# A change to a kernel

A Trainium2 kernel in Tile. Each change is traced through the code before it is run; then its result is given, and at the end why.

## The kernel

This version passes the check below. Parts that the changes do not touch are left out, as marked.

~~~python
import math
from contextlib import ExitStack
import concourse.bass as bass
import concourse.tile as tile
from concourse import mybir
from concourse._compat import with_exitstack
from concourse.masks import make_identity
F32 = mybir.dt.float32
F32R = mybir.dt.float32r
BF16 = mybir.dt.bfloat16
AF = mybir.ActivationFunctionType
ALU = mybir.AluOpType
AX = mybir.AxisListType
P = 128
NHEADS = 16
DK = 8
NG = 4
HR = 32
NPC = 3
HV = 32
GROUPS = (3, 4, 4, 3, 2)
SPG = max(GROUPS)
BIG = 3.0e38
LEAD = 20
LN_EPS = 1e-5
DEN_MIN = 1e-9
# ... lines 27 to 45 left out
):
    nc = tc.nc
    B, L, D = x.shape
    E, F = w1T.shape[1], w1T.shape[2]
    NT = L // P
    NFC = F // P
    SCALE = 1.0 / math.sqrt(DK)
    assert D == P and L == 512 and NT == 4
    const = ctx.enter_context(tc.tile_pool(name="const", bufs=1))
    work = ctx.enter_context(tc.tile_pool(name="work", bufs=2))
    small = ctx.enter_context(tc.tile_pool(name="small", bufs=2))
    ps = ctx.enter_context(tc.tile_pool(name="ps", bufs=1, space=bass.MemoryType.PSUM))
    group = ctx.enter_context(tc.tile_pool(name="group", bufs=3))
    dram = ctx.enter_context(tc.tile_pool(name="dram", bufs=2, space=bass.MemoryType.DRAM))
    banks = ps.tile([P, 8, 512], F32, name="banks")
    SCORES, MAXIMA, HIDDEN, ELSE, AV = 0, 2, 4, 6, 7
# ... lines 62 to 65 left out
    def age(*ks):
        return min(dealt[0] - freed[k] if k in freed else -1 for k in ks)
    def take(k):
        del freed[k]
        return k
    def release(*ks):
        for k in ks:
            assert k not in freed
            freed[k] = dealt[0]
    def take_pair(home):
        if shared[0] and (home != HIDDEN or AV in freed):
            home = max((SCORES, MAXIMA, HIDDEN), key=lambda k: age(k, k + 1))
        k = home
        return take(k), take(k + 1)
    def pair(ks):
        return banks[:, ks[0] : ks[1] + 1, :]
    def one(dtype=F32):
        def worth(k):
            return age(k, k ^ 1) - 800 if k < ELSE else min(age(k), 800)
        k = max((k for k in sorted(freed) if shared[0] or k >= ELSE), key=worth)
        held.append(take(k))
        bank = banks[:, k, :]
        return bank if dtype == F32 else bank.bitcast(dtype)
    def mm(out, lhsT, rhs, start=True, stop=True):
        nc.tensor.matmul(out, lhsT, rhs, start=start, stop=stop)
        dealt[0] += 2 * rhs.shape[-1]
    class Counted:
        ISSUE = 150
        walked = 0
        def __getattr__(self, name):
            op = getattr(nc.vector, name)
            def counted(*args, **kwargs):
                wide = max(a[:].free_size() for a in args if hasattr(a, "shape"))
                self.walked += wide + self.ISSUE
                return op(*args, **kwargs)
            return counted
    dve = Counted()
    def turned(out, src, identity):
        nc.tensor.transpose(out, src, identity)
        dealt[0] += P
    ident = const.tile([P, P], F32, name="ident")
    make_identity(nc, ident)
    xts = {}
    def load_x(b):
        xt = work.tile([P, NT, D], F32, tag="xt", name=f"xt{b}", bufs=3)
        nc.sync.dma_start(xt, x[b].rearrange("(p t) d -> p t d", t=NT))
        xts[b] = xt
    load_x(0)
    dense = const.tile([P, 4, D], F32, name="dense")
    for i, w in enumerate((wqT, wkT, wvT, woT)):
        nc.sync.dma_start(dense[:, i, :], w)
    gate = const.tile([P, E], F32, name="gate")
    nc.sync.dma_start(gate, gateT)
    bvb = const.tile([P, D], F32, name="bvb")
    nc.sync.dma_start(bvb, bv.partition_broadcast(P))
    bob = const.tile([P, D], F32, name="bob")
    nc.sync.dma_start(bob, bo.partition_broadcast(P))
    bqk = const.tile([P, 2], F32, name="bqk")
    for i, bias in enumerate((bq, bk)):
        nc.sync.dma_start(bqk[:, i : i + 1], bias.rearrange("(d o) -> d o", o=1))
    NOPS = 3
    qts, kts, mts = [], [], []
    for i in range(NOPS):
        qts.append(const.tile([P, 2, L], F32R, name=f"qt{i}"))
        kts.append(const.tile([P, 2, L], F32R, name=f"kt{i}"))
        mts.append(const.tile([P, 2, L], BF16, name=f"mt{i}"))
    ones_b = const.tile([P, P], BF16, name="ones_b")
    nc.gpsimd.memset(ones_b, 1.0)
    ident_b = const.tile([P, P], BF16, name="ident_b")
    dve.tensor_copy(ident_b, ident)
    keymask = const.tile([P, 1], F32, name="keymask")
# ... lines 137 to 139 left out
    for i in range(2):
        va = const.tile([P, NT, NHEADS, HV], F32, name=f"vaug{i}")
# ... lines 142 to 147 left out
    revidx = const.tile([P, E], F32, name="revidx")
    for e in range(E):
        dve.memset(revidx[:, e : e + 1], float(E - e))
    mhalf = const.tile([P, NT], F32, name="mhalf")
    dve.memset(mhalf, -0.5)
    WROW = 2 * F + NFC * D
    wcat = dram.tile([E * P, WROW], F32, name="wcat")
    def concat_weights():
        rows = wcat.rearrange("(e p) c -> p e c", p=P)
        nc.sync.dma_start(rows[:, :, 0:F], w1T)
        nc.sync.dma_start(rows[:, :, F : 2 * F], w3T)
        nc.sync.dma_start(rows[:, :, 2 * F : WROW], w2T.rearrange("p e c d -> p e (c d)"))
    def tiles_of(cap):
        return 2 * cap // P + E - 1
    CAP = SPG * L
    JT = CAP // P
    KT = tiles_of(CAP)
    before = const.tile([P, P], F32, name="before")
    nc.gpsimd.memset(before, 1.0)
    nc.gpsimd.affine_select(
        before, before, pattern=[[1, P]], compare_op=ALU.is_gt, fill=0.0, base=0,
        channel_multiplier=-1,
    )
    zeros = const.tile([P, 512], F32, name="zeros")
    nc.gpsimd.memset(zeros, 0.0)
    ones = const.tile([P, P], F32, name="ones")
    nc.gpsimd.memset(ones, 1.0)
    ones8 = const.tile([P, E], F32, name="ones8")
    dve.memset(ones8, 1.0)
    zero8 = const.tile([P, E], F32, name="zero8")
    dve.memset(zero8, 0.0)
    edge = const.tile([P, JT], F32, name="edge")
    for j in range(JT):
        dve.memset(edge[:, j : j + 1], float(j * P))
    kidx = const.tile([P, KT], F32, name="kidx")
    for k in range(KT):
        dve.memset(kidx[:, k : k + 1], float(k))
    pidx_i = const.tile([P, 1], mybir.dt.int32, name="pidx_i")
    nc.gpsimd.iota(pidx_i, pattern=[[0, 1]], base=0, channel_multiplier=1)
    pidx = const.tile([P, 1], F32, name="pidx")
    dve.tensor_copy(pidx, pidx_i)
    def transposed(dst, src_tiles):
        for t, s in enumerate(src_tiles):
            turned(dst[:, t * P : (t + 1) * P], s, ident)
    def layernorm(dst, z, tag):
        st = small.tile([P, NT, 6], F32, tag="lnst", name=f"lnst{tag}")
        mv = small.tile([P, NT, 2], F32, tag="lnmv", name=f"lnmv{tag}")
        for t in range(NT):
            dve.bn_stats(st[:, t, :], z[:, t, :])
            if t % 2 == 1:
                yield None
        for t in range(NT):
            dve.bn_aggr(mv[:, t, :], st[:, t, :])
        rs = small.tile([P, NT], F32, tag="lnrs", name=f"lnrs{tag}")
        dve.tensor_scalar_add(rs, mv[:, :, 1], LN_EPS)
        nc.gpsimd.tensor_tensor(rs, rs, mhalf, ALU.pow)
        yield REST
        yield None
        off = small.tile([P, NT], F32, tag="lnoff", name=f"lnoff{tag}")
        dve.scalar_tensor_tensor(off, mv[:, :, 0], -1.0, rs, ALU.mult, ALU.mult)
        for t in range(NT):
            nc.scalar.activation(
                dst[:, t, :], z[:, t, :], AF.Identity, bias=off[:, t : t + 1],
                scale=rs[:, t : t + 1],
            )
    ONE = "one"
    PAIR = "pair"
    TURN = "turn"
    NOW = "now"
    POOL = "pool"
    REST = "rest"
    SCORE = 680
    qkrows, xTs, vas, xbs, nms, oTs = {}, {}, {}, {}, {}, {}
    def project(b):
        xt = xts[b]
        yield ONE
        pt = one()
        transposed(pt, [xt[:, t, :] for t in range(NT)])
        xT = work.tile([P, L], F32, tag="xT", name=f"xT{b}", bufs=3)
        nc.scalar.copy(xT, pt)
        xTs[b] = xT
        qkrows[b] = [
            dram.tile([NHEADS, HR, L], F32, tag=f"{n}row", name=f"{n}row{b}") for n in "qk"
        ]
        for i, rows in enumerate(qkrows[b]):
# ... lines 233 to 235 left out
            hi = work.tile([P, L], F32R, tag=f"hi{i}", name=f"hi{i}_{b}", bufs=1)
            nc.scalar.activation(hi, qk, AF.Identity, bias=bqk[:, i : i + 1])
            lo = work.tile([P, L], F32R, tag=f"lo{i}", name=f"lo{i}_{b}", bufs=1)
# ... lines 239 to 243 left out
    def values(b):
        yield ONE
        xt, xT = xts.pop(b), xTs.pop(b)
        xb = work.tile([P, NT, D], F32, tag="xb", name=f"xb{b}", bufs=3)
# ... lines 248 to 265 left out
    def operands(b, half):
        return tuple(o[(2 * b + half) % NOPS] for o in (qts, kts, mts))
    def load_operands(b, half):
        for o, rows in zip(operands(b, half), qkrows[b]):
            nc.sync.dma_start(
                o.bitcast(F32),
                rows[8 * half : 8 * half + 8, :, :].rearrange("(s j) r l -> (j r) s l", j=4),
            )
    def maxima(b, n):
        half, s, t, m = n // 16, n // 8 % 2, n // 2 % 4, 1 - n % 2
        qt, kt, _ = operands(b, half)
        if n % 16 == 0:
            nms[b, half] = small.tile([P, NT, 2, 4], F32, tag="nm", name=f"nm{b}_{half}")
        ks = take_pair(MAXIMA)
        pm = pair(ks)
        for u in range(2):
            at = slice(HR * (2 * m + u), HR * (2 * m + u + 1))
            nc.tensor.matmul(
                pm[:, u, :], qt[at, s, t * P : (t + 1) * P], kt[at, s, :], start=True, stop=True
            )
        dealt[0] += SCORE // 2
        return ks, nms[b, half][:, t, s, 2 * m : 2 * m + 2]
    def reduce_maxima(ks, nm):
        dve.tensor_reduce(nm, pair(ks), AX.X, ALU.max, negate=True)
        release(*ks)
    def put_maxima(b, half):
        yield NOW
        nm = nms.pop((b, half)).rearrange("p t s j -> p t j s")
        pc = small.tile([P, NT, 4, NPC, 2], BF16, tag="pc", name=f"pc{b}_{half}")
        for r in range(NPC):
            dve.tensor_copy(pc[:, :, :, r, :], nm)
            if r < NPC - 1:
                rest = small.tile([P, NT, 4, 2], F32, tag="rest", name=f"rest{b}_{half}_{r}")
                dve.tensor_tensor(rest, nm, pc[:, :, :, r, :], ALU.subtract)
                nm = rest
        yield ONE
        n = 8 * NPC
        pm = one(BF16)
        for t in range(NT):
            turned(
                pm[0:n, t * P : (t + 1) * P],
                pc[:, t, :, :, :].rearrange("p j r s -> p (j r s)"), ident_b,
            )
        mT = work.tile([n, L], BF16, tag="mT", name=f"mT{b}_{half}", bufs=1)
        nc.scalar.copy(mT, pm[0:n, 0:L])
        mt = operands(b, half)[2]
        for j in range(4):
            nc.sync.dma_start(
                mt[HR * j : HR * j + NPC, :, :], mT[2 * NPC * j : 2 * NPC * (j + 1), :]
            )
# ... lines 316 to 321 left out
        for first in (True, False):
# ... lines 323 to 338 left out
    def exponentials(b, n, ks):
        ex = work.tile([P, 2, L], F32, tag="ex", name=f"ex{b}_{n}", bufs=4)
        nc.scalar.activation(ex, pair(ks), AF.Exp, scale=SCALE)
        release(*ks)
        exs[b, n] = ex
    def weighted(b, n):
# ... lines 345 to 352 left out
        if c == NT - 1:
            oT = work.tile([P, L], F32, tag="oT", name=f"oT{b}_{g}", bufs=5)
            nc.scalar.copy(oT, av)
            oTs[b, g] = oT
    def after_attention(b, grp):
        at = work.tile([P, NT, D], F32, tag="at", name=f"at{b}", bufs=1)
        aw = work.tile([P, NT, NHEADS, 18], F32, tag="aw", name=f"aw{b}", bufs=1)
        for t in range(NT):
            yield ONE
            po = one()
            transposed(po, [oTs[b, g][:, t * P : (t + 1) * P] for g in range(NG)])
            nc.scalar.copy(aw[:, t, :, :], po.rearrange("p (h r) -> p h r", r=HV)[:, :, 0:18])
        yield None
        n = NT * NHEADS
        heads = aw.rearrange("p t h r -> p (t h) r")
        dve.scalar_tensor_tensor(
            heads[:, :, 17], heads[:, :, 16], DEN_MIN, heads[:, :, 17], ALU.mult, ALU.max
        )
        den = small.tile([P, n, 2], F32, tag="den", name=f"den{b}")
        dve.reciprocal(den, heads[:, :, 16:18])
        yield None
        both = work.tile([P, n, 2, DK], F32, tag="both", name=f"both{b}", bufs=1)
        dve.tensor_tensor(
            both,
            heads[:, :, 0:16].rearrange("p h (s d) -> p h s d", d=DK),
            den.unsqueeze(3).to_broadcast([P, n, 2, DK]),
            ALU.mult,
        )
        nc.gpsimd.tensor_tensor(
            at.rearrange("p t (h d) -> p (t h) d", d=DK), both[:, :, 0, :], both[:, :, 1, :], ALU.add
        )
        yield None
        yield ONE
        pa = one()
        transposed(pa, [at[:, t, :] for t in range(NT)])
        aT = work.tile([P, L], F32, tag="aT", name=f"aT{b}", bufs=1)
        nc.scalar.copy(aT, pa)
        yield ONE
        pa = one()
        for t in range(NT):
            mm(pa[:, t * D : (t + 1) * D], aT[:, t * P : (t + 1) * P], dense[:, 3, :])
        z = work.tile([P, NT, D], F32, tag="z", name=f"z{b}")
        dve.tensor_tensor(
            z, pa.rearrange("p (t d) -> p t d", d=D), xbs.pop(b), ALU.add
        )
        yield None
        x1 = work.tile([P, NT, D], F32, tag="x1", name=f"x1_{b}")
        yield from layernorm(x1, z, f"a{b}")
        nc.sync.dma_start(grp.x1[b - grp.first], x1.rearrange("p t d -> p (t d)"))
        yield ONE
        px = one()
        transposed(px, [x1[:, t, :] for t in range(NT)])
        x1T = work.tile([P, L], F32, tag="x1T", name=f"x1T{b}", bufs=1)
        nc.scalar.copy(x1T, px)
        yield from route(b, x1, x1T, grp)
        if b == grp.first + grp.size - 1:
            yield None
            yield from plan(grp)
            ready.append(grp)
    class Group:
        def __init__(self, g):
            self.g, self.size, self.first = g, GROUPS[g], sum(GROUPS[:g])
            self.cap = self.size * L
            self.tiles = tiles_of(self.cap)
            self.puts = f"puts{g}"
            self.xg = xgs[g % 2][0 : E * self.cap, :]
            self.yg = dram.tile([KT * P, D], F32, tag="yg", name=f"yg{g}")[0 : self.tiles * P, :]
            self.x1 = dram.tile([SPG, P, NT * D], F32, tag="x1d", name=f"x1d{g}", bufs=3)
            self.wts = group.tile([P, SPG, 2, NT], F32, tag="wts", name=f"wts{g}")
            self.rank = group.tile([P, SPG, 2, NT], F32, tag="rk", name=f"rk{g}")
            self.oh = group.tile([P, SPG, 2 * NT, E], F32, tag="oh", name=f"oh{g}")
            self.count = zero8
            self.last = False
    xgs = []
    for i in range(2):
        xgs.append(dram.tile([E * CAP, D], F32, name=f"xg{i}", bufs=1))
    CLEARS = 8
    def clear(i, part):
        rows = E * CAP // CLEARS
        wide = rows * D // P
        nc.sync.dma_start(
            xgs[i][part * rows : (part + 1) * rows, :]
            .rearrange("(p r) d -> p (r d)", p=P).rearrange("p (n c) -> p n c", c=512),
            zeros.unsqueeze(1).to_broadcast([P, wide // 512, 512]),
        )
    def route(b, x1, x1T, grp):
        i = b - grp.first
        yield ONE
        pg = one()
        for t in range(NT):
            mm(pg[:, t * E : (t + 1) * E], x1T[:, t * P : (t + 1) * P], gate)
        lg = small.tile([P, 2, NT, E], F32, tag="lg", name=f"lg{b}")
        nc.scalar.copy(lg[:, 0, :, :], pg[:, 0 : NT * E].rearrange("p (t e) -> p t e", e=E))
        mx = small.tile([P, 2, NT], F32, tag="mx", name=f"mx{b}")
        oh = grp.oh[:, i, :, :].rearrange("p (s t) e -> p s t e", s=2)
        ix = small.tile([P, 2, NT], F32, tag="ix", name=f"ix{b}")
        wide = [P, NT, E]
        for s in range(2):
            yield None
            if s == 1:
                dve.scalar_tensor_tensor(
                    lg[:, 1, :, :], oh[:, 0, :, :], -BIG, lg[:, 0, :, :], ALU.mult, ALU.add
                )
            dve.tensor_reduce(mx[:, s, :], lg[:, s, :, :], AX.X, ALU.max)
            eq = small.tile(wide, F32, tag="eq", name=f"eq{b}_{s}")
            dve.tensor_tensor(
                eq, lg[:, s, :, :], mx[:, s, :].unsqueeze(2).to_broadcast(wide), ALU.is_equal
            )
            dve.tensor_tensor(eq, eq, revidx.unsqueeze(1).to_broadcast(wide), ALU.mult)
            dve.tensor_reduce(ix[:, s, :], eq, AX.X, ALU.max)
            dve.tensor_tensor(
                oh[:, s, :, :], eq, ix[:, s, :].unsqueeze(2).to_broadcast(wide), ALU.is_equal
            )
        yield None
        ab = small.tile(wide, F32, tag="ab", name=f"ab{b}")
        dve.scalar_tensor_tensor(
            ab, lg[:, 0, :, :], -1.0, lg[:, 0, :, :], ALU.mult, ALU.max
        )
        fac = small.tile([P, 2, NT, E], F32, tag="fac", name=f"fac{b}")
        for s in range(2):
            dve.tensor_tensor(
                fac[:, s, :, :], ab, mx[:, s, :].unsqueeze(2).to_broadcast(wide), ALU.max
            )
        yield None
        dif = small.tile([P, 2 * NT, E], F32, tag="dif", name=f"dif{b}")
        dve.tensor_tensor(
            dif,
            mx.rearrange("p s t -> p (s t)").unsqueeze(2).to_broadcast([P, 2 * NT, E]),
            lg.rearrange("p s t e -> p (s t) e"),
            ALU.subtract,
        )
        keep = small.tile([P, 2 * NT, E], F32, tag="keep", name=f"keep{b}")
# ... lines 485 to 487 left out
        ez = small.tile([P, 2 * NT, E], F32, tag="ez", name=f"ez{b}")
# ... lines 489 to 491 left out
        sm = small.tile([P, 2 * NT], F32, tag="sm", name=f"sm{b}")
# ... lines 493 to 501 left out
        sel = small.tile(wide, F32, tag="sel", name=f"sel{b}")
# ... lines 503 to 509 left out
        pre = small.tile([P, 2, NT, E], F32, tag="pre", name=f"pre{b}")
        nc.scalar.copy(pre, pk[:, 0 : 2 * n].rearrange("p (s t e) -> p s t e", s=2, e=E))
        yield None
        rank = small.tile([P, NT + 1, E], F32, tag="rank", name=f"rank{b}")
        dve.tensor_copy(rank[:, 0, :], grp.count)
        for t in range(NT):
            dve.tensor_tensor(
                rank[:, t + 1, :], rank[:, t, :], pre[:, 1, t, :], ALU.add
            )
        grp.count = rank[:, NT, :]
        full = small.tile(wide, F32, tag="full", name=f"full{b}")
        dve.tensor_tensor(
            full, rank[:, 0:NT, :], pre[:, 0, :, :], ALU.add
        )
        yield None
        own = small.tile([P, 2, NT, E], F32, tag="own", name=f"own{b}")
        for s in range(2):
            dve.tensor_tensor(own[:, s, :, :], oh[:, s, :, :], full, ALU.mult)
        dve.tensor_reduce(grp.rank[:, i, :, :], own, AX.X, ALU.add)
        slot = small.tile([P, 2, NT], F32, tag="slot", name=f"slot{b}")
        dve.tensor_scalar(
            slot, ix, -float(grp.cap), float(E * grp.cap), ALU.mult, ALU.add
        )
        sloti = small.tile([P, 2, NT], mybir.dt.int32, tag="sloti", name=f"sloti{b}")
        dve.tensor_tensor(sloti, slot, grp.rank[:, i, :, :], ALU.add)
        for t in range(NT):
            for s in range(2):
                yield POOL
                put = nc.gpsimd.indirect_dma_start(
                    out=grp.xg, out_offset=bass.IndirectOffsetOnAxis(ap=sloti[:, s, t : t + 1], axis=0),
                    in_=x1[:, t, :], in_offset=None,
                    bounds_check=E * grp.cap - 1, oob_is_err=True,
                )
                tc.declare_no_dep(put.ins, group=grp.puts, reason="rows of different tokens")
                tc.add_to_no_dep_group(grp.puts, put.ins)
    def plan(grp):
        g, I32 = grp.g, mybir.dt.int32
        JT, KT = grp.cap // P, grp.tiles
        full = small.tile([P, E, JT], F32, tag="pl_full", name=f"pl_full{g}")
# ... lines 549 to 552 left out
        num = small.tile([P, E], F32, tag="pl_num", name=f"pl_num{g}")
        dve.tensor_reduce(num, full, AX.X, ALU.add)
        end = small.tile([P, E], F32, tag="pl_end", name=f"pl_end{g}")
        dve.tensor_tensor_scan(end, ones8, num, 0.0, ALU.mult, ALU.add)
        yield None
        past = small.tile([P, KT, E], F32, tag="pl_past", name=f"pl_past{g}")
        wide = [P, KT, E]
        dve.tensor_tensor(
            past, kidx[:, 0:KT].unsqueeze(2).to_broadcast(wide), end.unsqueeze(1).to_broadcast(wide), ALU.is_ge
        )
        ek = small.tile([P, KT], F32, tag="pl_ek", name=f"pl_ek{g}")
        dve.tensor_reduce(ek, past, AX.X, ALU.add)
        dve.tensor_tensor(past, past, num.unsqueeze(1).to_broadcast(wide), ALU.mult)
        jk = small.tile([P, KT], F32, tag="pl_jk", name=f"pl_jk{g}")
        dve.tensor_reduce(jk, past, AX.X, ALU.add)
        dve.tensor_tensor(jk, kidx[:, 0:KT], jk, ALU.subtract)
        yield None
        dve.tensor_scalar_min(ek, ek, float(E - 1))
        dve.tensor_scalar_min(jk, jk, float(JT - 1))
        grp.rows = group.tile([P, 2 * KT], I32, tag="rows", name=f"rows{g}")
        rows = grp.rows.rearrange("p (k s) -> p k s", s=2)
        dve.tensor_scalar_mul(rows[:, :, 0], ek, float(P))
        dve.tensor_scalar_mul(jk, jk, float(P))
        dve.scalar_tensor_tensor(rows[:, :, 1], ek, float(grp.cap), jk, ALU.mult, ALU.add)
        first = small.tile([P, E], F32, tag="pl_first", name=f"pl_first{g}")
        dve.tensor_tensor(first, end, num, ALU.subtract)
        dve.tensor_scalar_mul(first, first, float(P))
        n = grp.size * 2 * NT
        yield None
        base = small.tile([P, n, E], F32, tag="pl_base", name=f"pl_base{g}")
        dve.tensor_tensor(
            base, grp.oh[:, 0 : grp.size, :, :].rearrange("p i q e -> p (i q) e"),
            first.unsqueeze(1).to_broadcast([P, n, E]), ALU.mult,
        )
        back = small.tile([P, n], F32, tag="pl_back", name=f"pl_back{g}")
        dve.tensor_reduce(back, base, AX.X, ALU.add)
        grp.yrow = group.tile([P, SPG, 2, NT], I32, tag="yrow", name=f"yrow{g}")
        dve.tensor_tensor(
            grp.yrow[:, 0 : grp.size, :, :].rearrange("p i s t -> p (i s t)"), back,
            grp.rank[:, 0 : grp.size, :, :].rearrange("p i s t -> p (i s t)"), ALU.add,
        )
    FETCHES = 4
    def fetch(grp, k):
        g = grp.g
        ws = work.tile([P, WROW], F32, tag="ws", name=f"ws{g}_{k}", bufs=6)
        if k % FETCHES == 0:
            why = "plan() clamps both"
            n = min(2 * FETCHES, 2 * (grp.tiles - k))
            _, at = nc.values_load_multi_w_load_instructions(
                grp.rows[0:1, 2 * k : 2 * k + n], engines=[mybir.EngineType.SP], min_val=0,
                max_val=E * CAP, skip_runtime_bounds_check_because=why,
            )
            grp.at = [
                nc.s_assert_within(
                    r, 0, (E * grp.cap - P) if i % 2 else (E - 1) * P,
                    skip_runtime_bounds_check_because=why,
                )
                for i, r in enumerate(at)
            ]
        wat, xat = grp.at[k % FETCHES * 2 : k % FETCHES * 2 + 2]
        nc.sync.dma_start(ws, wcat[bass.ds(wat, P), :])
        xs = work.tile([P, D], F32, tag="xs", name=f"xs{g}_{k}", bufs=3)
        nc.sync.dma_start(xs, grp.xg[bass.ds(xat, P), :])
        return ws, xs
    def experts(grp):
        g, KT = grp.g, grp.tiles
        got, xsTs, hTs = {}, {}, {}
        def up(k, s, ks):
            for c in range(NFC):
                if c == NFC // 2:
                    yield None
                f = s * F + c * P
                mm(banks[:, ks[s], c * P : (c + 1) * P], got[k][0][:, f : f + P], xsTs[k])
        def activate(k, ks):
            th = work.tile([P, 512], F32, tag="th", name=f"th{g}_{k}", bufs=2)
            nc.scalar.activation(th, banks[:, ks[0], :], AF.Tanh, scale=0.5)
            hT = work.tile([P, 512], F32, tag="hT", name=f"hT{g}_{k}", bufs=3)
            def before():
                dve.scalar_tensor_tensor(th, th, 1.0, banks[:, ks[0], :], ALU.add, ALU.mult)
                release(ks[0])
            def beside():
                dve.tensor_tensor(hT, th, banks[:, ks[1], :], ALU.mult)
                release(ks[1])
                hTs[k] = hT
            late.append(before)
            return beside
        def down_and_turn(j, k):
            pt = one()
            yx = work.tile([P, 2, D], F32, tag="yx", name=f"yx{g}_{k}", bufs=4)
            lo, hi = 0 if j >= 0 else 1, 2 if k < KT else 1
            if k < KT:
                turned(pt[:, D : 2 * D], got[k][1], ident)
                xsTs[k] = yx[:, 1, :]
            if j >= 0:
                while j not in hTs:
                    late.pop(0)()
                ws, hT = got.pop(j)[0], hTs.pop(j)
                for c in range(NFC):
                    mm(
                        pt[:, 0:D], hT[:, c * P : (c + 1) * P],
                        ws[:, 2 * F + c * D : 2 * F + (c + 1) * D],
                        start=(c == 0), stop=(c == NFC - 1),
                    )
            nc.scalar.copy(
                yx[:, lo:hi, :], pt[:, lo * D : hi * D].rearrange("p (s d) -> p s d", d=D)
            )
            if j >= 0:
                nc.sync.dma_start(grp.yg[j * P : (j + 1) * P, :], yx[:, 0, :])
        for k in range(AHEAD):
            got[k] = fetch(grp, k)
        for _ in range(WAIT):
            yield TURN
        yield ONE
        down_and_turn(-1, 0)
        for k in range(KT + 2):
            grp.last = k >= KT - 1
            if k < KT:
                yield PAIR
                ks = take_pair(HIDDEN)
                yield from up(k, 0, ks)
                beside = activate(k, ks)
            if k > 1 or k + 1 < KT:
                yield ONE
                down_and_turn(k - 2, k + 1)
            if k < KT:
                yield None
                yield from up(k, 1, ks)
                late.append(beside)
                if k + AHEAD < KT:
                    got[k + AHEAD] = fetch(grp, k + AHEAD)
    def finish(grp, i):
        b = grp.first + i
        yt = work.tile([P, 2, NT, D], F32, tag="yt", name=f"yt{b}", bufs=1)
        for t in range(NT):
            for s in range(2):
                yield POOL
                nc.gpsimd.indirect_dma_start(
                    out=yt[:, s, t, :], out_offset=None, in_=grp.yg,
                    in_offset=bass.IndirectOffsetOnAxis(ap=grp.yrow[:, i, s, t : t + 1], axis=0),
                    bounds_check=grp.tiles * P - 1, oob_is_err=True,
                )
        for _ in range(spare[0]):
            yield REST
        xr = work.tile([P, NT, D], F32, tag="xr", name=f"xr{b}", bufs=1)
        nc.sync.dma_start(xr.rearrange("p t d -> p (t d)"), grp.x1[i])
        z = work.tile([P, NT, D], F32, tag="z", name=f"z2_{b}")
        for t in range(NT):
            w = grp.wts[:, i, :, t : t + 1]
            dve.scalar_tensor_tensor(
                z[:, t, :], yt[:, 0, t, :], w[:, 0, :], xr[:, t, :], ALU.mult, ALU.add
            )
            dve.scalar_tensor_tensor(
                z[:, t, :], yt[:, 1, t, :], w[:, 1, :], z[:, t, :], ALU.mult, ALU.add
            )
            if t % 2 == 1:
                yield None
        y = work.tile([P, NT, D], F32, tag="y", name=f"y{b}", bufs=1)
        yield from layernorm(y, z, f"f{b}")
        nc.sync.dma_start(out[b].rearrange("(p t) d -> p t d", t=NT), y)
    ready, finishing, late = [], [], []
    spare = [3]
    UNITS = 32
    FULL = 2400
    EASE = 2300
    PATIENCE = 3
    WAIT = 8
    AHEAD = 3
    CHAIN = 32
    BASE = 1450
    TILE = 12 * 2 * P + P
    grps, active, begun, finals, running = {}, [], {}, [], []
    class Steps:
        def __init__(self, gen):
            self.gen, self.last = gen, None
            self.more()
        def of(self, grp):
            self.grp, self.left = grp, grp.tiles * TILE
            after = grp.first + grp.size + (GROUPS[grp.g + 1] if grp.g + 1 < len(GROUPS) else 0)
            self.until = UNITS * after + CHAIN + WAIT - 2
            return self
        def more(self):
            self.need = next(self.gen, "end")
            while held:
                release(held.pop())
            return self.need != "end"
    def start(turn, gen):
        begun.setdefault(turn, []).append(gen)
    def call(f, *args):
        yield None
        f(*args)
# ... lines 743 to 758 left out
    def everything():
        for gen in (project(0),):
# ... lines 761 to 765 left out
        turn, last_final, carry, served = -LEAD, -UNITS, 0, dve.walked
        end = UNITS * B
        while turn < end + 2 or active or running or finishing or ready or late:
# ... lines 769 to 772 left out
            before_turn = dealt[0]
            served = min(served + EASE, dve.walked)
            shared[0] = turn >= end + 2 or all(gen.need == TURN for gen in running)
            if now:
                unit = scores(b, n)
                next(unit)
            if ahead:
                pm = maxima(*divmod(turn + LEAD, UNITS))
            if now:
                exponentials(b, n, next(unit))
            if ahead:
                reduce_maxima(*pm)
                if (turn + LEAD) % 16 == 15:
                    gen = put_maxima((turn + LEAD) // UNITS, (turn + LEAD) % UNITS // 16)
                    active.insert(0, Steps(gen))
            while late:
                late.pop(0)()
            active.extend(Steps(gen) for gen in begun.pop(turn, []))
            if n == 2 and 0 < b <= B:
                g = next(g for g in range(len(GROUPS)) if b <= sum(GROUPS[: g + 1]))
                if g not in grps:
                    grps[g] = Group(g)
                active.append(Steps(after_attention(b - 1, grps[g])))
            if finishing and (turn - last_final >= UNITS - 16 or turn >= end):
                if not any(gen in active for gen in finals):
                    finals.append(Steps(finishing.pop(0)))
                    active.append(finals[-1])
                    last_final = turn
            if ready and all(gen.grp.last for gen in running) and len(running) < 2:
                grp = ready.pop(0)
                running.append(Steps(experts(grp)).of(grp))
            gen = next((gen for gen in active if gen.need == ONE), None)
            order = [gen] if gen else []
            order += [gen for gen in active if gen.need != ONE]
            put = None
            for gen in order:
                if gen.need == POOL and put:
                    continue
                if gen.last is None:
                    gen.last = turn
                if gen.need in (ONE, NOW, POOL, REST) or dve.walked - served < FULL or turn >= end or turn - gen.last > PATIENCE:
                    gen.last, put = turn, put or gen.need == POOL
                    if not gen.more():
                        active.remove(gen)
            if n % 2 == 1 and 1 < turn <= end + 1:
                weighted(*divmod(turn - 3, UNITS))
            for gen in running:
                if gen.need == TURN:
                    gen.more()
            if running:
                gen = running[0]
                goal = gen.left / max(gen.until - turn, 1)
                if turn >= end and gen.grp.g == len(GROUPS) - 1:
                    goal = TILE // 2
                    spare[0] = 6 if finishing else 0
                elif turn < end:
                    goal += BASE
# ... lines 830 to 849 left out
def kernel(**inputs):
# ... lines 851 to 853 left out
    def lay(a, *perm):
        a = np.asarray(a)
        return np.ascontiguousarray(a.transpose(perm) if perm else a)
    g = {k: np.asarray(v) for k, v in inputs.items()}
    E, F, D = g["L0_ffn_w1"].shape
# ... lines 859 to 871 left out
    for name, a in laid.items():
        arrays[f"in_{name}"] = a
        args.append(
            nc.dram_tensor(f"in_{name}", a.shape, mybir.dt.from_np(a.dtype), kind="ExternalInput").ap()
        )
    args.append(nc.dram_tensor("out_0", laid["x"].shape, F32, kind="ExternalOutput").ap())
# ... lines 878 to 882 left out
~~~

## The check

Each version is built for the chip and then run in the instruction-level simulator with its race detector on. The run must end, and the outputs must be finite and agree with the reference within bounds. A version can fail by a data race, a semaphore race, a deadlock, NaN or inf, wrong values, a read of memory that it has not written, or a refusal by the build. The simulator fills memory that was never written with NaN and refuses most reads of bytes that still belong to an earlier tile. Tile gives a tile its slot at its first write; tiles of one tag take their slots in the order in which the code first writes them, while other ready work may be reordered; a deadlock over slots is found when the kernel is built.

## Change 1, to the kernel above

~~~diff
--- before.py
+++ after.py
@@ -162,13 +162,14 @@
     CAP = SPG * L
     JT = CAP // P
     KT = tiles_of(CAP)
+    ZW = 528
     before = const.tile([P, P], F32, name="before")
     nc.gpsimd.memset(before, 1.0)
     nc.gpsimd.affine_select(
         before, before, pattern=[[1, P]], compare_op=ALU.is_gt, fill=0.0, base=0,
         channel_multiplier=-1,
     )
-    zeros = const.tile([P, 512], F32, name="zeros")
+    zeros = const.tile([P, ZW], F32, name="zeros")
     nc.gpsimd.memset(zeros, 0.0)
     ones = const.tile([P, P], F32, name="ones")
     nc.gpsimd.memset(ones, 1.0)
@@ -189,6 +190,17 @@
     def transposed(dst, src_tiles):
         for t, s in enumerate(src_tiles):
             turned(dst[:, t * P : (t + 1) * P], s, ident)
+    XW = D + 4
+    YROWS = SPG * NT * P * 2
+    token = const.tile([P, SPG, NT], F32, name="token")
+    dve.tensor_scalar_mul(token[:, 0, 0:1], pidx, float(2 * NT))
+    for t in range(1, NT):
+        dve.tensor_scalar_add(token[:, 0, t : t + 1], token[:, 0, 0:1], float(2 * t))
+    for i in range(1, SPG):
+        dve.tensor_scalar_add(token[:, i, :], token[:, 0, :], float(i * P * NT * 2))
+    nobody = const.tile([P, 2], F32, name="nobody")
+    dve.tensor_scalar_add(nobody[:, 0:1], pidx, float(YROWS))
+    dve.tensor_scalar_mul(nobody[:, 1:2], nobody[:, 0:1], -1.0)
     def layernorm(dst, z, tag):
         st = small.tile([P, NT, 6], F32, tag="lnst", name=f"lnst{tag}")
         mv = small.tile([P, NT, 2], F32, tag="lnmv", name=f"lnmv{tag}")
@@ -207,13 +219,12 @@
         dve.scalar_tensor_tensor(off, mv[:, :, 0], -1.0, rs, ALU.mult, ALU.mult)
         for t in range(NT):
             nc.scalar.activation(
-                dst[:, t, :], z[:, t, :], AF.Identity, bias=off[:, t : t + 1],
+                dst[:, t, 0:D], z[:, t, :], AF.Identity, bias=off[:, t : t + 1],
                 scale=rs[:, t : t + 1],
             )
     ONE = "one"
     PAIR = "pair"
     TURN = "turn"
-    NOW = "now"
     POOL = "pool"
     REST = "rest"
     SCORE = 680
@@ -289,7 +300,7 @@
         dve.tensor_reduce(nm, pair(ks), AX.X, ALU.max, negate=True)
         release(*ks)
     def put_maxima(b, half):
-        yield NOW
+        yield None
         nm = nms.pop((b, half)).rearrange("p t s j -> p t j s")
         pc = small.tile([P, NT, 4, NPC, 2], BF16, tag="pc", name=f"pc{b}_{half}")
         for r in range(NPC):
@@ -396,12 +407,15 @@
             z, pa.rearrange("p (t d) -> p t d", d=D), xbs.pop(b), ALU.add
         )
         yield None
-        x1 = work.tile([P, NT, D], F32, tag="x1", name=f"x1_{b}")
+        x1 = work.tile([P, NT, XW], F32, tag="x1", name=f"x1_{b}")
+        nc.gpsimd.tensor_copy(x1[:, :, D], token[:, b - grp.first, :])
         yield from layernorm(x1, z, f"a{b}")
-        nc.sync.dma_start(grp.x1[b - grp.first], x1.rearrange("p t d -> p (t d)"))
+        nc.sync.dma_start(
+            grp.x1[b - grp.first].rearrange("p (t d) -> p t d", d=D), x1[:, :, 0:D]
+        )
         yield ONE
         px = one()
-        transposed(px, [x1[:, t, :] for t in range(NT)])
+        transposed(px, [x1[:, t, 0:D] for t in range(NT)])
         x1T = work.tile([P, L], F32, tag="x1T", name=f"x1T{b}", bufs=1)
         nc.scalar.copy(x1T, px)
         yield from route(b, x1, x1T, grp)
@@ -415,25 +429,24 @@
             self.cap = self.size * L
             self.tiles = tiles_of(self.cap)
             self.puts = f"puts{g}"
+            self.gets = f"gets{g}"
             self.xg = xgs[g % 2][0 : E * self.cap, :]
-            self.yg = dram.tile([KT * P, D], F32, tag="yg", name=f"yg{g}")[0 : self.tiles * P, :]
+            self.yd = dram.tile([YROWS + P, D], F32, tag="yd", name=f"yd{g}")
             self.x1 = dram.tile([SPG, P, NT * D], F32, tag="x1d", name=f"x1d{g}", bufs=3)
             self.wts = group.tile([P, SPG, 2, NT], F32, tag="wts", name=f"wts{g}")
-            self.rank = group.tile([P, SPG, 2, NT], F32, tag="rk", name=f"rk{g}")
-            self.oh = group.tile([P, SPG, 2 * NT, E], F32, tag="oh", name=f"oh{g}")
             self.count = zero8
             self.last = False
     xgs = []
     for i in range(2):
-        xgs.append(dram.tile([E * CAP, D], F32, name=f"xg{i}", bufs=1))
+        xgs.append(dram.tile([E * CAP, XW], F32, name=f"xg{i}", bufs=1))
     CLEARS = 8
     def clear(i, part):
         rows = E * CAP // CLEARS
-        wide = rows * D // P
+        wide = rows * XW // P
         nc.sync.dma_start(
             xgs[i][part * rows : (part + 1) * rows, :]
-            .rearrange("(p r) d -> p (r d)", p=P).rearrange("p (n c) -> p n c", c=512),
-            zeros.unsqueeze(1).to_broadcast([P, wide // 512, 512]),
+            .rearrange("(p r) d -> p (r d)", p=P).rearrange("p (n c) -> p n c", c=ZW),
+            zeros.unsqueeze(1).to_broadcast([P, wide // ZW, ZW]),
         )
     def route(b, x1, x1T, grp):
         i = b - grp.first
@@ -444,7 +457,7 @@
         lg = small.tile([P, 2, NT, E], F32, tag="lg", name=f"lg{b}")
         nc.scalar.copy(lg[:, 0, :, :], pg[:, 0 : NT * E].rearrange("p (t e) -> p t e", e=E))
         mx = small.tile([P, 2, NT], F32, tag="mx", name=f"mx{b}")
-        oh = grp.oh[:, i, :, :].rearrange("p (s t) e -> p s t e", s=2)
+        oh = small.tile([P, 2, NT, E], F32, tag="oh", name=f"oh{b}")
         ix = small.tile([P, 2, NT], F32, tag="ix", name=f"ix{b}")
         wide = [P, NT, E]
         for s in range(2):
@@ -464,6 +477,7 @@
                 oh[:, s, :, :], eq, ix[:, s, :].unsqueeze(2).to_broadcast(wide), ALU.is_equal
             )
         yield None
+        nc.gpsimd.tensor_copy(x1[:, :, D + 1], ix[:, 0, :])
         ab = small.tile(wide, F32, tag="ab", name=f"ab{b}")
         dve.scalar_tensor_tensor(
             ab, lg[:, 0, :, :], -1.0, lg[:, 0, :, :], ALU.mult, ALU.max
@@ -525,13 +539,14 @@
         own = small.tile([P, 2, NT, E], F32, tag="own", name=f"own{b}")
         for s in range(2):
             dve.tensor_tensor(own[:, s, :, :], oh[:, s, :, :], full, ALU.mult)
-        dve.tensor_reduce(grp.rank[:, i, :, :], own, AX.X, ALU.add)
+        rk = small.tile([P, 2, NT], F32, tag="rk", name=f"rk{b}")
+        dve.tensor_reduce(rk, own, AX.X, ALU.add)
         slot = small.tile([P, 2, NT], F32, tag="slot", name=f"slot{b}")
         dve.tensor_scalar(
             slot, ix, -float(grp.cap), float(E * grp.cap), ALU.mult, ALU.add
         )
         sloti = small.tile([P, 2, NT], mybir.dt.int32, tag="sloti", name=f"sloti{b}")
-        dve.tensor_tensor(sloti, slot, grp.rank[:, i, :, :], ALU.add)
+        dve.tensor_tensor(sloti, slot, rk, ALU.add)
         for t in range(NT):
             for s in range(2):
                 yield POOL
@@ -562,34 +577,34 @@
         )
         ek = small.tile([P, KT], F32, tag="pl_ek", name=f"pl_ek{g}")
         dve.tensor_reduce(ek, past, AX.X, ALU.add)
+        step = small.tile([P, E], F32, tag="pl_step", name=f"pl_step{g}")
+        dve.tensor_scalar_mul(step, grp.count, -1.0)
+        dve.tensor_tensor(step[:, 0 : E - 1], step[:, 0 : E - 1], grp.count[:, 1:E], ALU.add)
+        steps = small.tile([P, KT, E], F32, tag="pl_steps", name=f"pl_steps{g}", bufs=1)
+        dve.tensor_tensor(steps, past, step.unsqueeze(1).to_broadcast(wide), ALU.mult)
+        own = small.tile([P, KT], F32, tag="pl_own", name=f"pl_own{g}")
+        dve.tensor_reduce(own, steps, AX.X, ALU.add)
+        yield None
         dve.tensor_tensor(past, past, num.unsqueeze(1).to_broadcast(wide), ALU.mult)
         jk = small.tile([P, KT], F32, tag="pl_jk", name=f"pl_jk{g}")
         dve.tensor_reduce(jk, past, AX.X, ALU.add)
         dve.tensor_tensor(jk, kidx[:, 0:KT], jk, ALU.subtract)
-        yield None
         dve.tensor_scalar_min(ek, ek, float(E - 1))
         dve.tensor_scalar_min(jk, jk, float(JT - 1))
+        yield None
         grp.rows = group.tile([P, 2 * KT], I32, tag="rows", name=f"rows{g}")
         rows = grp.rows.rearrange("p (k s) -> p k s", s=2)
         dve.tensor_scalar_mul(rows[:, :, 0], ek, float(P))
         dve.tensor_scalar_mul(jk, jk, float(P))
         dve.scalar_tensor_tensor(rows[:, :, 1], ek, float(grp.cap), jk, ALU.mult, ALU.add)
-        first = small.tile([P, E], F32, tag="pl_first", name=f"pl_first{g}")
-        dve.tensor_tensor(first, end, num, ALU.subtract)
-        dve.tensor_scalar_mul(first, first, float(P))
-        n = grp.size * 2 * NT
-        yield None
-        base = small.tile([P, n, E], F32, tag="pl_base", name=f"pl_base{g}")
-        dve.tensor_tensor(
-            base, grp.oh[:, 0 : grp.size, :, :].rearrange("p i q e -> p (i q) e"),
-            first.unsqueeze(1).to_broadcast([P, n, E]), ALU.mult,
-        )
-        back = small.tile([P, n], F32, tag="pl_back", name=f"pl_back{g}")
-        dve.tensor_reduce(back, base, AX.X, ALU.add)
-        grp.yrow = group.tile([P, SPG, 2, NT], I32, tag="yrow", name=f"yrow{g}")
-        dve.tensor_tensor(
-            grp.yrow[:, 0 : grp.size, :, :].rearrange("p i s t -> p (i s t)"), back,
-            grp.rank[:, 0 : grp.size, :, :].rearrange("p i s t -> p (i s t)"), ALU.add,
+        dve.tensor_scalar_add(jk, jk, pidx)
+        grp.mark = group.tile([P, 3, KT], F32, tag="mark", name=f"mark{g}")
+        dve.tensor_scalar(grp.mark[:, 0, :], ek, -1.0, float(E), ALU.mult, ALU.add)
+        dve.scalar_tensor_tensor(
+            grp.mark[:, 1, :], own, grp.count[:, 0:1], jk, ALU.add, ALU.is_gt
+        )
+        dve.tensor_scalar(
+            grp.mark[:, 2, :], grp.mark[:, 1, :], nobody[:, 1:2], nobody[:, 0:1], ALU.mult, ALU.add
         )
     FETCHES = 4
     def fetch(grp, k):
@@ -611,12 +626,12 @@
             ]
         wat, xat = grp.at[k % FETCHES * 2 : k % FETCHES * 2 + 2]
         nc.sync.dma_start(ws, wcat[bass.ds(wat, P), :])
-        xs = work.tile([P, D], F32, tag="xs", name=f"xs{g}_{k}", bufs=3)
+        xs = work.tile([P, XW], F32, tag="xs", name=f"xs{g}_{k}", bufs=3)
         nc.sync.dma_start(xs, grp.xg[bass.ds(xat, P), :])
         return ws, xs
     def experts(grp):
         g, KT = grp.g, grp.tiles
-        got, xsTs, hTs = {}, {}, {}
+        got, xsTs, hTs, tos = {}, {}, {}, {}
         def up(k, s, ks):
             for c in range(NFC):
                 if c == NFC // 2:
@@ -641,8 +656,19 @@
             yx = work.tile([P, 2, D], F32, tag="yx", name=f"yx{g}_{k}", bufs=4)
             lo, hi = 0 if j >= 0 else 1, 2 if k < KT else 1
             if k < KT:
-                turned(pt[:, D : 2 * D], got[k][1], ident)
+                xs = got[k][1]
+                turned(pt[:, D : 2 * D], xs[:, 0:D], ident)
                 xsTs[k] = yx[:, 1, :]
+                to = small.tile([P, 1], F32, tag="to", name=f"to{g}_{k}", bufs=4)
+                mark = grp.mark[:, :, k : k + 1]
+                nc.gpsimd.tensor_scalar(
+                    to, xs[:, D + 1 : D + 2], mark[:, 0, :], xs[:, D : D + 1],
+                    ALU.is_equal, ALU.add,
+                )
+                tos[k] = small.tile([P, 1], mybir.dt.int32, tag="toi", name=f"toi{g}_{k}", bufs=4)
+                nc.gpsimd.tensor_scalar(
+                    tos[k], to, mark[:, 1, :], mark[:, 2, :], ALU.mult, ALU.add
+                )
             if j >= 0:
                 while j not in hTs:
                     late.pop(0)()
@@ -657,7 +683,13 @@
                 yx[:, lo:hi, :], pt[:, lo * D : hi * D].rearrange("p (s d) -> p s d", d=D)
             )
             if j >= 0:
-                nc.sync.dma_start(grp.yg[j * P : (j + 1) * P, :], yx[:, 0, :])
+                get = nc.gpsimd.indirect_dma_start(
+                    out=grp.yd, out_offset=bass.IndirectOffsetOnAxis(ap=tos.pop(j), axis=0),
+                    in_=yx[:, 0, :], in_offset=None,
+                    bounds_check=YROWS + P - 1, oob_is_err=True,
+                )
+                tc.declare_no_dep(get.ins, group=grp.gets, reason="rows of different slots")
+                tc.add_to_no_dep_group(grp.gets, get.ins)
         for k in range(AHEAD):
             got[k] = fetch(grp, k)
         for _ in range(WAIT):
@@ -682,27 +714,24 @@
                     got[k + AHEAD] = fetch(grp, k + AHEAD)
     def finish(grp, i):
         b = grp.first + i
-        yt = work.tile([P, 2, NT, D], F32, tag="yt", name=f"yt{b}", bufs=1)
-        for t in range(NT):
-            for s in range(2):
-                yield POOL
-                nc.gpsimd.indirect_dma_start(
-                    out=yt[:, s, t, :], out_offset=None, in_=grp.yg,
-                    in_offset=bass.IndirectOffsetOnAxis(ap=grp.yrow[:, i, s, t : t + 1], axis=0),
-                    bounds_check=grp.tiles * P - 1, oob_is_err=True,
-                )
+        n = P * NT * 2
+        yt = work.tile([P, NT, 2, D], F32, tag="yt", name=f"yt{b}", bufs=1)
+        nc.sync.dma_start(
+            yt, grp.yd[i * n : (i + 1) * n, :].rearrange("(p t s) d -> p t s d", t=NT, s=2)
+        )
+        xr = work.tile([P, NT, D], F32, tag="xr", name=f"xr{b}", bufs=1)
+        nc.sync.dma_start(xr.rearrange("p t d -> p (t d)"), grp.x1[i])
         for _ in range(spare[0]):
             yield REST
-        xr = work.tile([P, NT, D], F32, tag="xr", name=f"xr{b}", bufs=1)
-        nc.sync.dma_start(xr.rearrange("p t d -> p (t d)"), grp.x1[i])
+        yield None
         z = work.tile([P, NT, D], F32, tag="z", name=f"z2_{b}")
         for t in range(NT):
             w = grp.wts[:, i, :, t : t + 1]
             dve.scalar_tensor_tensor(
-                z[:, t, :], yt[:, 0, t, :], w[:, 0, :], xr[:, t, :], ALU.mult, ALU.add
+                z[:, t, :], yt[:, t, 1, :], w[:, 0, :], xr[:, t, :], ALU.mult, ALU.add
             )
             dve.scalar_tensor_tensor(
-                z[:, t, :], yt[:, 1, t, :], w[:, 1, :], z[:, t, :], ALU.mult, ALU.add
+                z[:, t, :], yt[:, t, 0, :], w[:, 1, :], z[:, t, :], ALU.mult, ALU.add
             )
             if t % 2 == 1:
                 yield None
@@ -722,8 +751,8 @@
     TILE = 12 * 2 * P + P
     grps, active, begun, finals, running = {}, [], {}, [], []
     class Steps:
-        def __init__(self, gen):
-            self.gen, self.last = gen, None
+        def __init__(self, gen, urgent=False):
+            self.gen, self.urgent, self.last = gen, urgent, None
             self.more()
         def of(self, grp):
             self.grp, self.left = grp, grp.tiles * TILE
@@ -784,7 +813,7 @@
                 reduce_maxima(*pm)
                 if (turn + LEAD) % 16 == 15:
                     gen = put_maxima((turn + LEAD) // UNITS, (turn + LEAD) % UNITS // 16)
-                    active.insert(0, Steps(gen))
+                    active.insert(0, Steps(gen, urgent=True))
             while late:
                 late.pop(0)()
             active.extend(Steps(gen) for gen in begun.pop(turn, []))
@@ -792,8 +821,8 @@
                 g = next(g for g in range(len(GROUPS)) if b <= sum(GROUPS[: g + 1]))
                 if g not in grps:
                     grps[g] = Group(g)
-                active.append(Steps(after_attention(b - 1, grps[g])))
-            if finishing and (turn - last_final >= UNITS - 16 or turn >= end):
+                active.append(Steps(after_attention(b - 1, grps[g]), urgent=b == sum(GROUPS[: g + 1])))
+            if finishing and (turn - last_final >= UNITS - 10 or turn >= end):
                 if not any(gen in active for gen in finals):
                     finals.append(Steps(finishing.pop(0)))
                     active.append(finals[-1])
@@ -804,14 +833,16 @@
             gen = next((gen for gen in active if gen.need == ONE), None)
             order = [gen] if gen else []
             order += [gen for gen in active if gen.need != ONE]
-            put = None
+            put = False
             for gen in order:
                 if gen.need == POOL and put:
                     continue
                 if gen.last is None:
                     gen.last = turn
-                if gen.need in (ONE, NOW, POOL, REST) or dve.walked - served < FULL or turn >= end or turn - gen.last > PATIENCE:
-                    gen.last, put = turn, put or gen.need == POOL
+                free = dve.walked - served < FULL or gen.urgent or turn >= end
+                if gen.need in (ONE, POOL, REST) or free or turn - gen.last > PATIENCE:
+                    put = put or gen.need == POOL
+                    gen.last = turn
                     if not gen.more():
                         active.remove(gen)
             if n % 2 == 1 and 1 < turn <= end + 1:
~~~

### Trace

1. Hunks in order.
- `ZW = 528`, `zeros` becomes [P, 528].
- New constants `XW = 132`, `YROWS = 4*4*128*2 = 4096`, `token` [P,4,4], `nobody` [P,2].
- `layernorm` writes `dst[:, t, 0:D]`.
- `NOW` removed; `put_maxima` yields None.
- `x1` becomes [P, NT, 132]; GpSimd writes column D from `token`; store and transpose read `0:D`.
- `Group`: `yg`, `rank`, `oh` dropped; `yd` [4224, D] and group `gets` added; `xg` rows 132 wide.
- `clear` uses XW and ZW.
- `route`: `oh`, `rk` become `small` tiles; GpSimd writes column D+1 from `ix[:, 0, :]`.
- `plan`: `step`, `steps`, `own`, `grp.mark` added; `first`, `base`, `yrow` removed.
- `fetch`: `xs` [P, 132].
- `down_and_turn`: tiles `to`, `toi`; the store becomes a scatter into `yd`.
- `finish`: one plain load of `yd`, slots swapped.
- Scheduler: `urgent`, `UNITS - 10`.

2. `clear`: E is not printed as a number; `ones8`, `zero8` suggest 8. Then rows = 8*2048/8 = 2048, 16 rows per partition, wide = 2048*132/128 = 2112 = 4*528. The rearrange with c=528 divides evenly and all 132 columns of `xg` are zeroed.

3. Who writes the bytes of the new `x1`? Columns 0..127: `nc.scalar.activation(dst[:, t, 0:D], ...)`. Column 128: `nc.gpsimd.tensor_copy(x1[:, :, D], token[:, b - grp.first, :])`. Column 129: `nc.gpsimd.tensor_copy(x1[:, :, D + 1], ix[:, 0, :])`. `XW = D + 4` leaves columns 130 and 131. No added line writes them. The unprinted lines of `route` (485-509) are untouched by the diff and belong to a version where `x1` had only 128 columns, so they cannot have written columns 130 or 131.

4. Who reads them? The store to `grp.x1` and the transpose were narrowed to `0:D`. The scatter in `route` was not: `in_=x1[:, t, :]` with `out=grp.xg`, whose rows are now 132 wide. For b=0, t=0, s=0 the DMA reads bytes 0..527 of each partition's row, among them bytes 520..527, columns 130 and 131. Tag "x1" in `work` has two slots, written in order: `x1_0` slot A, `x1_1` slot B, `x1_2` slot A again. For `x1_0`, those 8 bytes per t were never written under that name: they hold NaN fill or bytes of no current tile. For `x1_2`, they lie in the slot used by `x1_0`, which also never wrote them. The check counts a read of memory that the version has not written as a failure. The read happens on every schedule, at the first scatter of batch 0.

5. Where would those bytes travel if the read were let through? Into `xg` columns 130, 131, then `nc.sync.dma_start(xs, grp.xg[bass.ds(xat, P), :])`. Readers of `xs`: `xs[:, 0:D]`, `xs[:, D + 1 : D + 2]`, `xs[:, D : D + 1]`. None touches 130 or 131, so no NaN reaches arithmetic or `out`. The fault is therefore the read itself, not a NaN in the output.

6. Index arithmetic. `token[p, i, t] = 8p + 2t + 1024i`. `finish` reads `yd[i*1024 : (i+1)*1024]` as "(p t s) d", row 8p + 2t + s. `ix` holds E - e (`slot = ix*(-cap) + E*cap = e*cap`), and `mark[:,0] = E - ek`. So `to = (ix0 == E - ek) + token`: s=1 for the first choice, s=0 for the second. `finish` pairs `yt[:, t, 1, :]` with `w[:, 0, :]`; the swap matches.

7. Validity mask. `step[e] = count[e+1] - count[e]` for e<7, `step[7] = -count[7]`. `past[k,e] = k >= end[e]`, taken before `past` is multiplied by `num`. The sum telescopes to `count[ek] - count[0]`; with all eight past it gives `-count[0]`. `mark1 = (own + count[0]) > jk*128 + p`, so valid rows get 1 and trailing tiles get 0 > p, false. `mark2 = mark1*(-(4096+p)) + 4096+p`. Example: count[0]=200, k=1, p=71: 200 > 199, valid; p=72: invalid, index 4168. Maximum 4223 = `bounds_check`. Indices are unique inside one DMA, as the Trainium skill, DMA: Bandwidth & Descriptors, demands. Every token has two choices, so all rows that `finish` reads for i < size are written.

8. Do the `gets` scatters race? `declare_no_dep` removes ordering among them, and spare rows 4096+p are written by several tiles: the last partial tile of each expert and every trailing tile (KT = 31 for size 3 against about 24 full tiles' worth). These are unordered writes to the same DRAM rows, contrary to the stated reason "rows of different slots". Whether the detector resolves indirect rows and reports this depends on behaviour not shown; the Trainium skill does not say. In any case it comes after group 0's experts start, later than step 4.

9. Operand legality. The GpSimd `tensor_scalar` calls take SBUF operands only, float32 pointer scalars [P,1]; no PSUM is involved. `to` is written and then read on the same partitions, so each Q7 core reads its own share. The int32 output from float arithmetic stays below 2^24. `dve.tensor_scalar` with `nobody[:, 1:2]`, `nobody[:, 0:1]` uses two scalars of one dtype. `step[:, 0:E-1]` in place against `grp.count[:, 1:E]` reads another tile, both from partition 0.

10. Slots. `toi` for k is written in `down_and_turn(k-3, k)` and released by the scatter in `down_and_turn(k, k+3)`. In that call `toi[k+3]` is written first, so k..k+3 are live: four tiles, `bufs=4`. `toi[k+4]` needs the scatter of k, issued one call earlier on the same queue. `oh` and `rk` live within one `route`, two slots each; with batches started 32 turns apart at most two overlap. `xs` (3 slots) gains a GpSimd reader in the same call as its transpose, so its lifetime is unchanged. `finish` now needs fewer steps (no eight POOL yields), though spacing grows to 22 turns. The pacing lines 830-849 are left out.

11. Space: `x1` +128 B, `xs` +48 B, `zeros` +64 B, `pl_steps` up to 39*8*4 = 1248 B, `mark` 3*468 B; `group.oh` (3*1024 B) and `pl_base` (2*1024 B) leave. The net change is a decrease.

12. Ranking. The indexing and slots close. The certain fault is `in_=x1[:, t, :]` reading columns 130 and 131, which nothing writes, met in batch 0's `route`. The unordered writes to the spare rows of `yd` are possible and later. The version is expected to stop on a read of unwritten memory; a pass needs the simulator to tolerate the DMA read of unwritten padding and the shared spare rows.

Verdict before the run: it reads memory that it has not written, or goes out of bounds (chance of passing: 30 in 100).

### Result

The version read memory that it had not written, or went out of bounds.

~~~text
RuntimeError: Attempt to read data for sbuf tensor x1_0_1001 (id: 136) accessed memory that's partially uninitialized
~~~

## Trying a fix

Steps 3 and 4 found this fault: `x1_0` is the first `x1` tile, and "partially uninitialized" fits columns 130 and 131, read by `in_=x1[:, t, :]`. The repair must write both; filling `D + 2 : XW` keeps the 132-column rows and the `ZW` arithmetic.

~~~diff
--- before.py
+++ after.py
@@ -410,4 +410,5 @@
         x1 = work.tile([P, NT, XW], F32, tag="x1", name=f"x1_{b}")
         nc.gpsimd.tensor_copy(x1[:, :, D], token[:, b - grp.first, :])
+        nc.gpsimd.memset(x1[:, :, D + 2 : XW], 0.0)
         yield from layernorm(x1, z, f"a{b}")
         nc.sync.dma_start(
~~~

Columns 0 to 127, 128, 129 and now 130 to 131 are all written before the scatter of each `x1`, in either slot. The patch adds one small Pool write per batch, no space and no new slot wait, since the `token` copy already opens the tile on Pool. The main risk is a fault hidden until now: `gets` scatters of different tiles share the spare rows from `YROWS`, which the race detector may report. Chance of passing: 68 in 100.

The patched version failed with a data race.

~~~text
RaceCondition: Single-core race (core 0)
WRITE(yd0_838) without proper synchronization with prior op WRITE(yd0_838) that updates DMASW4_49 to 176, but this WRITE only waited on DMASW4_49 >= 160. Both are SDMA packets (numbered per (queue, engine) ring, over the whole run, in the order their producers registered them): prior is packet #84 on SWDGE queue 0 (qPoolDynamic) engine 0; current is packet #85 on SWDGE queue 0 (qPoolDynamic) engine 0: same ring (engine 0), but no packet from #84 up to (not including) #85 carries DMB or WB, and a bit on the later packet itself orders nothing before it. Remedy: DMB or WB on the earlier packet (o [cut]
[cut]
~~~

### A second try, on top of the first

The uninitialized read is gone; a fault it hid now shows, the one step 8 thought possible. Two scatter packets, #84 and #85 on the ring of engine 0, write `yd0_838`; the earlier brings `DMASW4_49` to 176, while the later waited only for 160. The remedy text is cut. One ring orders no write after an earlier write. `mark[:, 2, :]` sends every unused slot p of every tile to `YROWS + p`, so two tiles with unused slots name one row, while `declare_no_dep` claims different rows. Used slots name distinct tokens and choices. The repair must make the claim true: slot p of tile k gets `YROWS + k * P + p`. Ordering the scatters instead would serialize writes whose data nobody reads.

~~~diff
--- before.py
+++ after.py
@@ -199,7 +199,8 @@
     for i in range(1, SPG):
         dve.tensor_scalar_add(token[:, i, :], token[:, 0, :], float(i * P * NT * 2))
-    nobody = const.tile([P, 2], F32, name="nobody")
-    dve.tensor_scalar_add(nobody[:, 0:1], pidx, float(YROWS))
-    dve.tensor_scalar_mul(nobody[:, 1:2], nobody[:, 0:1], -1.0)
+    nobody = const.tile([P, KT], F32, name="nobody")
+    dve.tensor_scalar_mul(nobody, kidx, float(P))
+    dve.tensor_scalar_add(nobody, nobody, pidx)
+    dve.tensor_scalar_add(nobody, nobody, float(YROWS))
     def layernorm(dst, z, tag):
         st = small.tile([P, NT, 6], F32, tag="lnst", name=f"lnst{tag}")
@@ -433,5 +434,5 @@
             self.gets = f"gets{g}"
             self.xg = xgs[g % 2][0 : E * self.cap, :]
-            self.yd = dram.tile([YROWS + P, D], F32, tag="yd", name=f"yd{g}")
+            self.yd = dram.tile([YROWS + KT * P, D], F32, tag="yd", name=f"yd{g}")[0 : YROWS + self.tiles * P, :]
             self.x1 = dram.tile([SPG, P, NT * D], F32, tag="x1d", name=f"x1d{g}", bufs=3)
             self.wts = group.tile([P, SPG, 2, NT], F32, tag="wts", name=f"wts{g}")
@@ -605,7 +606,6 @@
             grp.mark[:, 1, :], own, grp.count[:, 0:1], jk, ALU.add, ALU.is_gt
         )
-        dve.tensor_scalar(
-            grp.mark[:, 2, :], grp.mark[:, 1, :], nobody[:, 1:2], nobody[:, 0:1], ALU.mult, ALU.add
-        )
+        dve.tensor_tensor(grp.mark[:, 2, :], grp.mark[:, 1, :], nobody[:, 0:KT], ALU.mult)
+        dve.tensor_tensor(grp.mark[:, 2, :], nobody[:, 0:KT], grp.mark[:, 2, :], ALU.subtract)
     FETCHES = 4
     def fetch(grp, k):
@@ -688,5 +688,5 @@
                     out=grp.yd, out_offset=bass.IndirectOffsetOnAxis(ap=tos.pop(j), axis=0),
                     in_=yx[:, 0, :], in_offset=None,
-                    bounds_check=YROWS + P - 1, oob_is_err=True,
+                    bounds_check=YROWS + grp.tiles * P - 1, oob_is_err=True,
                 )
                 tc.declare_no_dep(get.ins, group=grp.gets, reason="rows of different slots")
~~~

Each slot of each tile now writes a row of its own: a used slot below 4096, an unused one at `YROWS + k * P + p`, so no two scatters of a group share a row. With 8 experts the largest index is 4096 + 39 * 128 - 1 = 9087, exact in float32 and within `bounds_check`. `nobody` grows by 148 bytes per partition, `yd` only in DRAM. What remains is a further fault, such as the load in `finish` against the scatters. Chance of passing: 77 in 100.

The patched version passed the check.

The run confirms both repairs together (not run on a chip): padding columns 130 and 131 are written, and unused slots have rows of their own, so the `gets` declaration holds without added order. Both faults are cured. The price is a Pool `memset` per batch and a `yd` of 9088 rows instead of 4224. No further place to mend shows.

## Why change 1 failed

Two rules decide the case. The first comes from the check and the first message: most reads of unwritten bytes fail, even one by a DMA that only carries them. Before the change the same `in_=x1[:, t, :]` read a D-wide tile that `layernorm` wrote whole.

By the code only the checker objects to the padding: the readers of `xs` take `0:D`, column D and column D+1, so it reaches no arithmetic (not run on a chip).

The second rule comes from the race detector: `declare_no_dep` takes away Tile's order but does not excuse writes to the same bytes, and one ring does not order a write after an earlier write. The original `puts` meet this, since each choice of each token gets a slot of its own, and `yg` was stored by plain DMAs to disjoint blocks `j * P : (j + 1) * P`. The spare rows broke it. `finish` reads none of them, so by the code the output did not depend on which write landed last. The patch makes the rows differ instead of ordering the scatters.

The trace in hindsight. Steps 3 and 4 decided the first failure and hold. Step 8 found the second: its doubt whether the detector resolves indirect rows is settled by the race report on `yd0` and by the pass once the rows differ.

The runs settle both doubts of step 12: the simulator tolerates neither the DMA read of unwritten padding nor the shared spare rows. The first failure hid the second.

Step 2 inferred E = 8 from the names `ones8` and `zero8`; steps 7, 8 and 11, the last forecast and the 9088 rows named above rest on it. Step 10 goes too far in calling the lifetime of `xs` unchanged: its slot now also waits for the Pool `tensor_scalar` that reads it, which changed neither result. Steps 3 and 10 rested partly on left-out lines of `route` and `everything`.

To carry over. When a tile's row is widened to carry extra columns, count the columns that have a writer against the declared width. Then check every reader still sliced with `:`, DMAs included, since the simulator refuses most reads of unwritten padding even when nothing uses it. When scatters are declared independent, check that their dummy rows differ too, not only the rows that are read.
